# A change to a kernel

A Trainium2 kernel in raw Bass. Each change is traced through the code before it is run; then its result is given, and at the end why.

## The inputs

The reference program's inputs, by name, type and shape:

~~~text
x: float32 [16, 128, 256]
ctx_1024: float32 [16, 128, 256]
L0_attn_Wqkv: float32 [768, 256]
L0_attn_bqkv: float32 [768]
L0_attn_gq: float32 [256]
L0_attn_gk: float32 [256]
L0_attn_Wout: float32 [256, 256]
L0_attn_bout: float32 [256]
L0_attn_gout: float32 [256]
L0_xattn_Wq: float32 [256, 256]
L0_xattn_Wk: float32 [256, 256]
L0_xattn_Wv: float32 [256, 256]
L0_xattn_Wproj: float32 [256, 256]
L0_ffn_attention_mask: float32 [4, 1, 1024, 1024]
L0_ffn_position_ids: int32 [4, 1024]
L0_ffn_router_w: float32 [256, 1]
L0_ffn_router_b: float32 [1]
L0_ffn_wq: float32 [256, 256]
L0_ffn_wk: float32 [256, 256]
L0_ffn_wv: float32 [256, 256]
L0_ffn_wo: float32 [256, 256]
L0_ffn_w1: float32 [256, 1024]
L0_ffn_w2: float32 [1024, 256]
L0_ffn_ln1: float32 [256]
L0_ffn_ln2: float32 [256]
L1_attn_w_qkv: float32 [256, 768]
L1_attn_b_qkv: float32 [768]
L1_attn_w_proj: float32 [256, 256]
L1_attn_b_proj: float32 [256]
L1_xattn_Wq: float32 [256, 256]
L1_xattn_Wk: float32 [256, 256]
L1_xattn_Wv: float32 [256, 256]
L1_xattn_Wo: float32 [256, 256]
L1_xattn_bo: float32 [256]
L1_ffn_router_w: float32 [16, 256]
L1_ffn_bias: float32 [16]
L1_ffn_gate_w: float32 [16, 256, 256]
L1_ffn_up_w: float32 [16, 256, 256]
L1_ffn_down_w: float32 [16, 256, 256]
L1_ffn_sh_gate_w: float32 [256, 512]
L1_ffn_sh_up_w: float32 [256, 512]
L1_ffn_sh_down_w: float32 [512, 256]
~~~

## The kernel

This version passes the check below. Parts that the changes do not touch are left out, as marked.

~~~python
from contextlib import ExitStack
import numpy as np
import concourse.bass as bass
from concourse import mybir
from concourse.alu_op_type import AluOpType as ALU
F32 = mybir.dt.float32
F32R = mybir.dt.float32r
BF16 = mybir.dt.bfloat16
I32 = mybir.dt.int32
ACT = mybir.ActivationFunctionType
AX = mybir.AxisListType
P = 128
B = 16
D = 256
KC = D // P
H = 16
# ... lines 17 to 22 left out
NW = P + HH
# ... lines 24 to 27 left out
S = SEL * TSEQ
F0 = 1024
FC = F0 // P
XW = D + 2
E = 16
# ... lines 33 to 39 left out
NY = 2
SR, YR, UR = 8, 4, 8
GROUPS, TOPG, TOPK = 4, 2, 4
EPG = E // GROUPS
MOE_SCALE = 2.5
RMS_EPS = 1.1920929e-07
LIN_EPS = 1e-06
FFN_EPS = 1e-06
LN_EPS = 1e-05
NEG = -1e30
FAR = -3e38
BIG = 3e38
MAGIC = 1.5 * 2.0 ** 23
PI = float(np.pi)
def layout(*fields):
    at, where = 0, {}
    for name, width in fields:
        where[name] = slice(at, at + width)
        at += width
    return where, at
# ... lines 60 to 66 stand in the diff
SPARSE, N_SPARSE = layout(("tri", P), ("ones", P), ("slotno", NSLOT), ("thr", TMAX), ("upto", E * E))
def constants():
    c = np.zeros((P, N_CONST), np.float32)
    p = np.arange(P)[:, None]
    j = np.arange(P)[None, :]
    c[:, CONST["ident"]] = p == j
    c[:, CONST["causal"]] = np.where(j <= p, 0.0, NEG)
    c[:, CONST["before"]] = j < p
    c[:, CONST["blocks"]] = p // HD == j // HD
    c[:, CONST["heads"]] = p // HD == np.arange(HH)[None, :]
    c[:, CONST["quads"]] = p // HD % QH == np.arange(QH)[None, :]
    c[:, CONST["pairs"]] = p // HD % 2 == np.arange(2)[None, :]
    inv = (1.0 / np.float32(10000.0) ** (np.arange(0, HD, 2, dtype=np.float32) / HD)).astype(np.float32)
    angle = np.arange(P, dtype=np.float32)[:, None] * inv[None, :]
    c[:, CONST["cos"]] = np.tile(np.repeat(np.cos(angle), 2, axis=1), (1, H))
    sine = np.stack([-np.sin(angle), np.sin(angle)], axis=-1).reshape(P, HD)
    c[:, CONST["sin"]] = np.tile(sine, (1, H))
    c[:, CONST["slots"]] = j
    c[:, CONST["seqslot"]] = (np.arange(B) % TSEQ)[None, :] * SEL
    c[:S, CONST["apart"]] = np.where(p[:S] // SEL == j[:, :S] // SEL, 0.0, FAR)
    c[:, CONST["invfreq"]] = inv
    c[:, CONST["key"]] = E - np.arange(E)
    c[:, CONST["half"]] = -0.5
    c[:, CONST["ln_eps"]] = LN_EPS
    c[:, CONST["rms_eps"]] = RMS_EPS
# ... lines 92 to 115 left out
class Turn:
    def __init__(self, b, p, half):
        self.b, self.p, self.half = b, p, half
        self.peeled = isinstance(b, int)
def turn(b):
    return Turn(b, b % 2, b // 2)
class Step:
    def __init__(self, sem, n, round=0, turns=B, tiles=0):
        self.sem, self.n, self.round, self.turns, self.tiles = sem, n, round, turns, tiles
    def again(self, round):
        return Step(self.sem, self.n, round, self.turns, self.tiles)
    def at(self, t, k, back=0):
# ... lines 128 to 132 left out
def wait(eng, step, t, k, back=0):
    if t.peeled and t.b + step.turns * step.round < back:
        return
    eng.wait_ge(step.sem, step.at(t, k, back))
def wait_end(eng, step):
    eng.wait_ge(step.sem, step.end())
def pipelined(eng, stages, start=0, stop=B, peel=0):
    deepest = max(lag for _, lag in stages)
    first = start + max(deepest + deepest % 2 + 2, peel)
    def iteration(i):
        for stage, lag in stages:
            if start <= i - lag < stop:
                stage(turn(i - lag))
    for i in range(start, first):
        iteration(i)
    with eng.Fori(first // 2, stop // 2) as j:
        for u in (0, 1):
            for stage, lag in stages:
                b = u - lag
                stage(Turn(2 * j + b, b % 2, j + b // 2))
    for i in range(stop, stop + deepest):
        iteration(i)
class Slot:
    def __init__(self, b, r, j):
        self.b, self.r, self.j = b, r, j
        self.p = r % 2
        self.peeled = isinstance(b, int)
    def ring(self, n, back=0):
        return (self.r - back) % n
    def lap(self, n, back=0):
# ... lines 163 to 177 left out
def chained(eng, rounds):
    deepest = max(lag for _, lag in rounds[0])
    total = B * len(rounds)
    for i in range(total + deepest):
        for k, (_, lag) in enumerate(rounds[0]):
            b = i - lag
            if 0 <= b < total and rounds[b // B][k][0] is not None:
                rounds[b // B][k][0](turn(b % B))
def build(nc, a):
    out = a["out"]
    with ExitStack() as ctx:
        def sb(name, shape, dt=F32):
            return ctx.enter_context(nc.sbuf_tensor(name, shape, dt))
        def sem(name):
            return ctx.enter_context(nc.semaphore(name))
        def step(name, n, turns=B, tiles=0):
            return Step(sem(name), n, 0, turns, tiles)
        bank = [ctx.enter_context(nc.psum_tensor(f"bank{i}", [P, 512], F32)) for i in range(8)]
        X = sb("X", [P, B, XW])
        const = sb("const", [P, N_CONST])
# ... lines 198 to 205 left out
        bn = [sb(f"bn{i}", [P, 6]) for i in range(2)]
        mv = [sb(f"mv{i}", [P, 2]) for i in range(2)]
# ... lines 208 to 210 left out
        def c(name, n=P):
            return const[0:n, CONST[name]]
        def row(name, n=P):
            return rows[0:n, ROWS[name]]
        ident = c("ident")
        ARENA, PLAIN, LATE = 42248, 14600, 14600
        with nc.sbuf_tensor("arena", [P, ARENA], F32) as arena:
# ... lines 218 to 220 left out
        class Carve:
            def __init__(self, at):
                self.at = at
            def __call__(self, *shape):
                n = int(np.prod(shape))
                self.at += self.at % 2
                view = arena[:, self.at:self.at + n]
                self.at += n
                assert self.at <= ARENA, self.at
                if len(shape) == 2:
                    view = view.rearrange("p (a b) -> p a b", b=shape[1])
                if len(shape) == 3:
                    view = view.rearrange("p (a b c) -> p a b c", b=shape[1], c=shape[2])
                return view
        A = Carve(0)
        a_w = A(KC, 3 * D)
        a_wout = A(KC, D)
        a_cos = A(2 * D)
# ... lines 239 to 247 stand in the diff
        a_kv = [A(KC, NW) for _ in range(2)]
        a_fT = [A(KC, P) for _ in range(2)]
        a_den = [A(KC, HH) for _ in range(2)]
        a_rden = [A(KC, HH) for _ in range(2)]
# ... lines 252 to 259 stand in the diff
        b_wp = A(KC, D)
        b_A = A(KC, D)
        b_B = A(KC, D)
        b_qT = [A(KC, P) for _ in range(2)]
        b_v = [A(D) for _ in range(2)]
        b_s = [A(P) for _ in range(2)]
        b_nmax = [A(1) for _ in range(2)]
        b_p = [A(P) for _ in range(2)]
        b_sum = [A(1) for _ in range(2)]
        b_rsum = [A(1) for _ in range(2)]
        b_pT = [A(P) for _ in range(2)]
        c_wqkv = A(KC, 3 * D)
        c_wo = A(KC, D)
        c_w1 = A(KC, F0)
        c_w2 = A(FC, D)
        c_mask = A(4, P)
        c_posi = A(4)
        c_rw = A(KC, P)
# ... lines 278 to 280 left out
        A = Carve(0)
# ... lines 282 to 305 left out
        A = Carve(weights_end)
# ... lines 307 to 313 left out
        A = Carve(0)
# ... lines 315 to 329 left out
        A = Carve(max(A.at, 13954))
# ... lines 331 to 333 left out
        A = Carve(PLAIN)
# ... lines 335 to 339 left out
        A = Carve(0)
# ... lines 341 to 356 left out
        A = Carve(B * KC * P)
        s_x = [A(GW) for _ in range(SR)]
        s_y = [A(D) for _ in range(YR)]
        A = Carve(0)
        t_bn, t_mv = A(B, 6), A(B, 2)
        t_std, t_rstd, t_off, t_shift = A(B), A(B), A(B), A(B)
        A = Carve(LATE)
# ... lines 364 to 386 left out
        l_fc = sem("l_fc")
        l_w = [sem("l_w_early"), sem("l_w_late")]
        l_sc = [sem(f"l_sc{i}") for i in range(3)]
        l_hs = [sem("l_hs0"), sem("l_hs1")]
        l_sx = [sem(f"l_sx{i}") for i in range(SR)]
        l_sy = [sem(f"l_sy{i}") for i in range(YR)]
        s_out = sem("s_out")
        t_add, t_bns, t_var, t_pow, t_neg, t_out = (sem(f"t_{name}") for name in ("add", "bns", "var", "pow", "neg", "out"))
        a_tab = sem("a_tab")
        copied = step("copied", 1)
        turned = step("turned", 1)
        xt_done = step("xt_done", 1)
        stats = step("stats", 2)
        rstd = step("rstd", 2)
        normed = step("normed", 1)
        a_qkp = step("a_qkp", 1)
        a_vp = step("a_vp", 1)
# ... lines 404 to 410 stand in the diff
        a_relu = step("a_relu", 2)
        a_kvp = step("a_kvp", 1)
        a_fTp = step("a_fTp", 1)
        a_kvm = step("a_kvm", 2)
        a_fTc = step("a_fTc", 1)
        a_nd = step("a_nd", 1)
        a_div = step("a_div", 3)
        a_atp = step("a_atp", 1)
        a_atc = step("a_atc", 1)
# ... lines 420 to 426 stand in the diff
        b_qp = step("b_qp", 1)
        b_vp = step("b_vp", 1)
        b_qc = step("b_qc", 1)
        b_vc = step("b_vc", 1)
        b_sp = step("b_sp", 1)
        b_max = step("b_max", 1)
        b_exp = step("b_exp", 1)
        b_pTp = step("b_pTp", 1)
        b_pTc = step("b_pTc", 2)
        b_yp = step("b_yp", 1)
        b_y = step("b_y", 1)
        c_prep = sem("c_prep")
        c_wp = step("c_wp", 1)
        c_wc = step("c_wc", 1)
        c_cnt = step("c_cnt", 4)
        c_kept = step("c_kept", 1)
        c_hot = step("c_hot", 1)
# ... lines 444 to 511 left out
        A_, B_, D_, E_, C_ = range(5)
# ... lines 513 to 517 left out
        def hold(eng):
            eng.sem_inc(held, 1)
        @block.sync
        def _(sp):
# ... lines 522 to 524 left out
            def load_ctx_b(t):
                if not t.peeled or t.b >= 2:
# ... lines 527 to 531 left out
            def load_ctx_e(t):
                vp = d_vp.again(1)
                if not t.peeled or t.b >= 2:
# ... lines 535 to 538 left out
            load_x(turn(0))
            load_x(turn(1))
            sp.dma_start(const[:], a["const"]).then_inc(l_const, 16)
            load_x(turn(2))
            sp.dma_start(X[:, :, 0:D], a["x"].rearrange("b p d -> p b d")).then_inc(l_x, 16)
            load_x(turn(3))
# ... lines 545 to 548 left out
            load_x(turn(4))
            sp.dma_start(c_wqkv, a["c_wqkv"]).then_inc(l_cw, 16)
            sp.dma_start(c_wo, a["c_wo"]).then_inc(l_cw, 16)
            load_x(turn(5))
            sp.dma_start(c_w1, a["c_w1"]).then_inc(l_cw, 16)
            load_x(turn(6))
            sp.dma_start(c_w2, a["c_w2"]).then_inc(l_cw, 16)
            load_x(turn(7))
# ... lines 557 to 563 left out
            load_ctx_b(turn(0))
            load_ctx_b(turn(1))
# ... lines 566 to 580 left out
            for b in range(5):
                load_ctx_e(turn(b))
            wait_end(sp, d_op.again(0))
            sp.wait_ge(l_fill, 16 * 4)
            for b in range(5, B):
                load_ctx_e(turn(b))
# ... lines 587 to 591 left out
            for b in range(B):
                wait(sp, h_yc, turn(b), 1)
# ... lines 594 to 596 left out
            def load_slot(t):
                if not t.peeled or t.b >= SR:
# ... lines 599 to 601 left out
                load_slot(Slot(i, i, 0))
            wait_end(sp, q_dp)
            for i in range(YR):
                sp.wait_ge(l_sy[i], 16 * ((NSLOT + YR - 1 - i) // YR))
            token_rows = ys[0:NY * B * P, :].rearrange("(b p f) d -> p b f d", p=P, f=NY)
            for i in range(SR):
                sp.dma_start(t_y[:, 2 * i:2 * i + 2], token_rows[:, 2 * i:2 * i + 2]).then_inc(l_sx[i], 16)
            for b in range(B):
                sp.wait_ge(t_out, b + 1)
                sp.dma_start(out[b], t_y[:, b, 1, :]).then_inc(s_out, 16)
            sp.wait_ge(s_out, 16 * B)
        @block.gpsimd
        def _(pool):
            def copy_x(round, before):
                step_ = copied.again(XT[round])
                def stage(t):
                    wait(pool, c_normed if before == C_ else normed.again(before), t, 1)
                    wait(pool, turned.again(XT[round]), t, 1, back=2)
# ... lines 620 to 626 stand in the diff
                    pool.tensor_tensor(lr[t.p][:, 0:1], mv[t.p][:, 1:2], c("ln_eps"), ALU.add).then_inc(rs.sem, 1)
                    wait(pool, rs, t, 1)
                    pool.tensor_tensor(lr[t.p][:, 1:2], lr[t.p][:, 0:1], c("half")[:, 0:1], ALU.pow).then_inc(rs.sem, 1)
                return stage
            pool.wait_ge(l_const, 16)
            def a_swap_(t):
                wait(pool, a_qkb, t, 1)
                wait(pool, a_rope, t, 1, back=2)
                q = a_qk[t.p].rearrange("p (n two) -> p n two", two=2)
                s_ = a_sin.rearrange("p (n two) -> p n two", two=2)
                o = a_sw[t.p].rearrange("p (n two) -> p n two", two=2)
                if t.peeled and t.b == 0:
                    pool.wait_ge(a_tab, 6)
                pool.tensor_tensor(o[:, :, 0], q[:, :, 1], s_[:, :, 0], ALU.mult).then_inc(a_swap.sem, 1)
                pool.tensor_tensor(o[:, :, 1], q[:, :, 0], s_[:, :, 1], ALU.mult).then_inc(a_swap.sem, 1)
            def a_turn_(t):
# ... lines 643 to 661 stand in the diff
                pool.tensor_copy(c_counts[:, t.b, :], c_small[t.p]).then_inc(c_kept.sem, 1)
            pipelined(pool, [(copy_x(C_, B_), 0), (c_kept_, 4)])
            for k in (0, 2):
                if k:
                    for g in range(TILES):
                        for r in range(NQ):
                            pool.wait_ge(d_max.sem, d_max.tile(g, 2 * r + 2))
                            v = c_S[g][0:S, QH * r:QH * (r + 1), :]
                            pool.tensor_tensor(v, v, c_mx[g][0:S, QH * r:QH * (r + 1)].unsqueeze(2)
                                               .to_broadcast([S, QH, S]), ALU.subtract).then_inc(c_sub, 1)
                for g in range(TILES):
                    pool.wait_ge(c_act, stage_at(0 if k == 0 else 5, g))
                    pool.tensor_scalar(c_st[g][0:S, 1 + k:2 + k], c_st[g][0:S, k:k + 1], FFN_EPS, None,
                                       ALU.add).then_inc(c_pool, 1)
                    pool.wait_ge(c_pool, 2 * (k // 2 * TILES + g) + 1)
                    pool.tensor_tensor(c_st[g][0:S, 4 + k:5 + k], c_st[g][0:S, 1 + k:2 + k], c("half", S)[:, 0:1],
                                       ALU.pow).then_inc(c_pool, 1)
            def c_power_(t):
                wait(pool, c_stats, t, 2)
                wait(pool, c_normed, t, 1, back=2)
                pool.tensor_tensor(c_lr[t.p][:, 0:1], c_mv[t.p][:, 1:2], c("ln_eps"), ALU.add).then_inc(c_rstd.sem, 1)
                wait(pool, c_rstd, t, 1)
                pool.tensor_tensor(c_lr[t.p][:, 1:2], c_lr[t.p][:, 0:1], c("half")[:, 0:1], ALU.pow)\
                    .then_inc(c_rstd.sem, 1)
            def c_final_(t):
                wait(pool, c_rstd, t, 2)
                pool.tensor_scalar(X[:, t.b, 0:D], cy[t.p], c_mv[t.p][:, 0:1], c_lr[t.p][:, 1:2],
                                   ALU.subtract, ALU.mult).then_inc(c_normed.sem, 1)
            rounds = []
            for n, round in enumerate((D_, E_)):
# ... lines 692 to 698 left out
                def d_xb_(t, n=n, round=round):
                    wait(pool, c_normed if n == 0 else normed.again(D_), t, 1)
                    wait(pool, d_y.again(n), t, 1, back=2)
                    hold(pool)
                    pool.tensor_tensor(d_xb[t.p], X[:, t.b, 0:D], row("bproj" if n == 0 else "bo"),
                                       ALU.add).then_inc(d_xbc.sem, 1)
                rounds.append([(copy_x(round, C_ if n == 0 else D_), 2), (c_power_ if n == 0 else None, 1),
                               (c_final_ if n == 0 else None, 1), (d_xb_, 5), (d_kx_, 3), (ln_power(round), 6)])
            chained(pool, rounds)
            wait(pool, f_tp, turn(0), 1)
# ... lines 709 to 714 left out
            for b in range(B):
# ... lines 716 to 722 left out
                wait(pool, f_stg, turn(b), 1)
                pool.wait_ge(f_tail.sem, 3 + 2 * (b + 1))
                for k in range(TOPK):
                    pool.indirect_dma_start(grid, bass.IndirectOffsetOnAxis(ap=f_to[:, b, k:k + 1], axis=0),
                                            f_sg[i][:, k, :], None).then_inc(l_sc[i], 16)
            def q_scatter_(t):
                half = t.b % NY
                if t.b >= NY:
                    pool.wait_ge(l_sy[t.ring(YR, NY)], 16 * (t.lap(YR, NY) + 1))
                wait(pool, q_yc, t, 1)
                hold(pool)
                number = s_x[t.ring(SR)].bitcast(I32)[:, D + 1 + half:D + 2 + half]
                pool.indirect_dma_start(ys, bass.IndirectOffsetOnAxis(ap=number, axis=0), s_y[t.ring(YR)], None,
                                        compute_op=ALU.add).then_inc(l_sy[t.ring(YR)], 16)
            for i in range(2):
                pool.wait_ge(l_hs[i], 16 * (B // 2))
            for i in range(NSLOT):
                q_scatter_(Slot(i, i, 0))
            for b in range(0, B, 2):
                pair = slice(b, b + 2)
                pool.wait_ge(t_var, b + 2)
# ... lines 744 to 750 stand in the diff
        def _(pe):
            def turn_x(round, o=bank[0]):
                tu = turned.again(XT[round])
                def stage(t):
                    wait(pe, copied.again(XT[round]), t, 1)
                    wait(pe, xt_done.again(XT[round]), t, 1, back=1)
                    for k in range(KC):
                        m = pe.transpose(o[:, k * P:(k + 1) * P], xs[t.p][:, k * P:(k + 1) * P], ident)
                    m.then_inc(tu.sem, 1)
                return stage
            def product(o, lhs, rhs):
                n = len(lhs)
                for k in range(n):
                    m = pe.matmul(o, lhs[k], rhs[k], start=k == 0, stop=k == n - 1)
                return m
            def split_product(o, lhs, rhs, last=True):
                n = len(lhs)
                for k in range(n):
# ... lines 769 to 776 left out
            def a_qkp_(t):
                pe.wait_ge(l_inT[t.p], 16 * (t.half + 1))
# ... lines 779 to 785 left out
            def a_kv_(t):
                if t.peeled and t.b == 0:
                    pe.wait_ge(l_const, 16)
                wait(pe, a_relu, t, 2)
# ... lines 790 to 809 left out
            def a_op_(t):
                if t.peeled and t.b == 0:
# ... lines 812 to 816 left out
            pipelined(pe, [(a_nd_, 4), (a_kv_, 3), (a_qkp_, 0), (a_atp_, 4), (a_vp_, 1), (a_op_, 4)])
# ... lines 818 to 824 left out
            def b_q_(t):
                wait(pe, xt_done.again(XT[B_]), t, 1)
                wait(pe, b_qc, t, 1, back=1)
                if t.peeled and t.b == 0:
# ... lines 829 to 833 left out
            def b_v_(t):
                pe.wait_ge(l_inT[t.p], 16 * (B // 2 + t.half + 1))
# ... lines 836 to 838 left out
            def b_s_(t):
                pe.wait_ge(l_inT[t.p], 16 * (B // 2 + t.half + 1))
                wait(pe, b_qc, t, 1)
                wait(pe, b_max, t, 1, back=1)
                if t.peeled and t.b == 0:
# ... lines 844 to 846 left out
            def b_pT_(t):
                wait(pe, b_exp, t, 1)
                wait(pe, b_pTc, t, 2, back=1)
                if t.peeled and t.b == 0:
                    wait_end(pe, a_fTc)
                pe.transpose(bank[4][:, 0:P], b_p[t.p], ident).then_inc(b_pTp.sem, 1)
            def b_y_(t):
# ... lines 854 to 856 left out
                if t.peeled and t.b == 0:
                    wait_end(pe, a_div)
                pe.matmul(bank[5][:, 0:D], b_pT[t.p], b_v[t.p], start=True, stop=True).then_inc(b_yp.sem, 1)
            pipelined(pe, [(b_pT_, 3), (b_s_, 2), (turn_x(B_), 0), (b_q_, 1), (b_v_, 2), (b_y_, 3)])
            def c_w_(t):
                wait(pe, xt_done.again(XT[C_]), t, 1)
                wait(pe, c_wc, t, 1, back=1)
                if t.peeled and t.b == 0:
# ... lines 865 to 868 left out
            pipelined(pe, [(turn_x(C_), 0), (c_w_, 1)])
            def c_gather_(g):
                def stage(t):
                    first, last = t.peeled and t.b == TSEQ * g, t.peeled and t.b == TSEQ * (g + 1) - 1
# ... lines 873 to 875 left out
                    m = 3 if not t.peeled else min(t.b, 3)
# ... lines 877 to 882 left out
                    pe.matmul(bank[2 + 4 * g][0:S, 0:XW], c_E[t.p][:, 0:S], X[:, t.b, :],
                              start=first, stop=last).then_inc(c_gp.sem, 1)
                return stage
            def c_masks_(g):
                def stage(t):
                    first, last = t.peeled and t.b == TSEQ * g, t.peeled and t.b == TSEQ * (g + 1) - 1
# ... lines 889 to 892 left out
            for g in range(TILES):
                pipelined(pe, [(c_masks_(g), 2), (c_gather_(g), 1)], TSEQ * g, TSEQ * (g + 1), peel=4)
            pe.wait_ge(l_cw, 96)
            tiles = [(g, turn(g)) for g in range(TILES)]
# ... lines 897 to 1004 left out
            for n, round in enumerate((D_, E_)):
                def weight(i, n=n):
                    return d_w[n][:, :, i * D:(i + 1) * D]
                def d_turn_(t, n=n, round=round):
                    wait(pe, d_qkc.again(n), t, 4, back=1)
                    if n == 0 and t.b + 2 < B:
                        wait(pe, c_y, turn(t.b + 2), 1)
                    turn_x(round, o=bank[1])(t)
                def d_proj_(t, n=n, round=round, weight=weight):
                    wait(pe, xt_done.again(XT[round]), t, 1)
                    wait(pe, d_qkc.again(n), t, 4, back=1)
                    if t.peeled and t.b == 0:
# ... lines 1017 to 1023 left out
                    if n == 1:
                        pe.wait_ge(l_inT[t.p], 16 * (2 * (B // 2) + t.half + 1))
# ... lines 1026 to 1092 left out
            def f_turn_(b):
                wait(pe, normed.again(E_), turn(b), 1)
                wait(pe, f_xt, turn(b), 1, back=2)
                for k in range(KC):
                    m = pe.transpose(bank[b % 2][:, k * P:(k + 1) * P],
                                     X[:, b, k * P:(k + 1) * P], ident)
                m.then_inc(f_tp.sem, 1)
            def f_lg_(b):
                wait(pe, f_xt, turn(b), 1)
                wait(pe, f_lc, turn(b), 1, back=2)
# ... lines 1103 to 1127 left out
            for i in range(B + 2):
                if i < B:
                    h_up_(turn(i))
                if 0 <= i - 1 < B:
                    h_turn_(turn(i - 1))
                if 0 <= i - 2 < B:
                    h_down_(turn(i - 2))
# ... lines 1135 to 1147 left out
            def q_up_(t):
# ... lines 1149 to 1151 left out
                if t.peeled and t.b == 0:
# ... lines 1153 to 1161 left out
            def q_down_(t):
# ... lines 1163 to 1165 left out
                if t.peeled and t.b == 0:
# ... lines 1167 to 1173 left out
        def _(act):
            act.dma_start(a_w, a["a_w"]).then_inc(l_aw, 16)
            first = ROWS["gk"].stop
            act.dma_start(rows[:, 0:first], a["rows"][0:first].partition_broadcast(P)).then_inc(l_rows, 16)
            act.dma_start(a_wout, a["a_wout"]).then_inc(l_awo, 16)
            act.dma_start(rows[:, first:], a["rows"][first:].partition_broadcast(P)).then_inc(l_rest, 16)
            act.dma_start(cols[:], a["cols"]).then_inc(l_rest, 16)
            def copy_xT(round, before, reader, src=bank[0]):
                xd = xt_done.again(XT[round])
                def stage(t):
                    wait(act, turned.again(XT[round]), t, 1)
                    if t.peeled and t.b < 2:
                        if round == E_:
                            wait(act, before, t, 1, back=2)
                        elif before is not None:
                            wait_end(act, before)
                    else:
                        wait(act, reader, t, 1, back=2)
                    act.copy(xT[t.p][:], src[:, 0:D].rearrange("p (k t) -> p k t", k=KC)).then_inc(xd.sem, 1)
# ... lines 1193 to 1210 stand in the diff
                act.copy(a_fT[t.p], bank[4][:, 0:D].rearrange("p (k t) -> p k t", k=KC)).then_inc(a_fTc.sem, 1)
            def a_atc_(t):
                wait(act, a_atp, t, 1)
                wait(act, a_op, t, 1, back=2)
# ... lines 1215 to 1224 stand in the diff
            act.copy(b_B, bank[2][:].rearrange("p (k n) -> p k n", k=KC)).then_inc(b_folded.sem, 1)
            def b_qc_(t):
                wait(act, b_qp, t, 1)
                wait(act, b_sp, t, 1, back=2)
                act.copy(b_qT[t.p], bank[1][:, 0:D].rearrange("p (k t) -> p k t", k=KC)).then_inc(b_qc.sem, 1)
            def b_exp_(t):
                wait(act, b_max, t, 1)
                wait(act, b_pTp, t, 1, back=2)
                wait(act, b_pTc, t, 1, back=2)
                act.activation(b_p[t.p], b_s[t.p], ACT.Exp, bias=b_nmax[t.p], scale=-1.0,
                               accum_out=b_sum[t.p]).then_inc(b_exp.sem, 1)
            pipelined(act, [(copy_xT(B_, None, b_qp), 0), (b_qc_, 1), (b_exp_, 2)])
            def c_U_(t):
                wait(act, c_Up, t, 1)
                wait(act, c_mp, t, 1, back=2)
                act.copy(c_U[t.p][:, 0:S], bank[3][:, 0:S]).then_inc(c_Uc.sem, 1)
                wait(act, c_ETp, t, 1)
                act.copy(c_ET[0:S, t.b, :], bank[5][0:S, 0:P]).then_inc(c_ETc.sem, 1)
            def c_wc_(t):
                wait(act, c_wp, t, 1)
                wait(act, c_cnt, t, 4, back=2)
                act.activation(c_wr[t.p], bank[1][:, 0:P], ACT.Identity, bias=row("router_b")).then_inc(c_wc.sem, 1)
            pipelined(act, [(copy_xT(C_, b_qp, c_wp), 0), (c_wc_, 1)])
            pipelined(act, [(c_U_, 0)])
            tiles = range(TILES)
            for g in tiles:
                act.wait_ge(c_dve, stage_at(0, g))
                act.activation(c_sqs[g][0:S, 0, :], c_sel[g][0:S, 0:D], ACT.Square, scale=D ** -0.5,
                               accum_out=c_st[g][0:S, 0:1]).then_inc(c_act, 1)
# ... lines 1254 to 1291 left out
            for g in tiles:
                act.wait_ge(c_dve, stage_at(5, g))
                act.activation(c_sqs[g][0:S, 1, :], c_x1[g][0:S], ACT.Square, scale=D ** -0.5, accum_out=c_st[g][0:S, 2:3])\
# ... lines 1295 to 1306 left out
            for n, round in enumerate((D_, E_)):
                def d_qkc_(t, n=n):
# ... lines 1309 to 1312 left out
                    for k in range(KC):
                        act.activation(d_kT[t.p][:, k, :], bank[1][:, D + k * P:D + (k + 1) * P], ACT.Identity,
                                       bias=cols[:, KC + k:KC + k + 1] if n == 0 else 0.0).then_inc(qk.sem, 1)
                    for k in range(KC):
                        act.activation(d_qT[t.p][:, k, :], bank[1][:, k * P:(k + 1) * P], ACT.Identity, scale=SCALE,
                                       bias=d_bq[:, k:k + 1] if n == 0 else 0.0).then_inc(qk.sem, 1)
# ... lines 1319 to 1345 left out
            for b in range(B):
                wait(act, f_tp, turn(b), 1)
# ... lines 1348 to 1351 left out
            def f_stage_(b):
                if b >= 3:
                    act.wait_ge(l_sc[b % 3], 64 * (b // 3))
                act.copy(f_sg[b % 3][:, :, 0:D], X[:, b:b + 1, 0:D].to_broadcast([P, 4, D])).then_inc(f_stg.sem, 1)
# ... lines 1356 to 1367 left out
            for i in range(B + 1):
                if i < B:
                    h_silu_(turn(i))
                if i >= 1:
                    h_back_(turn(i - 1))
# ... lines 1373 to 1394 left out
            for b in range(B):
                act.wait_ge(t_neg, b + 1)
                act.activation(t_y[:, b, 1, :], t_y[:, b, 0, :], ACT.Identity, scale=t_rstd[:, b:b + 1],
                               bias=t_shift[:, b:b + 1]).then_inc(t_out, 1)
        @block.vector
        def _(dve):
            def ln_stats(round):
                def stage(t):
                    ln_bn(round)(t)
                    ln_aggr(round)(t)
                return stage
            def ln_bn(round):
                def stage(t):
                    if round == A_:
                        wait(dve, a_y, t, 2)
                    dve.bn_stats(bn[t.p][:], y[t.p][:]).then_inc(stats.sem, 1)
                return stage
# ... lines 1412 to 1432 stand in the diff
            dve.memset(f_fill, 0.0).then_inc(f_filled, 1)
            dve.wait_ge(l_rows, 16)
            for i, gain in enumerate(("gq", "gk")):
                sl = slice(i * D, (i + 1) * D)
                dve.tensor_tensor(a_cos[:, sl], c("cos"), row(gain), ALU.mult).then_inc(a_tab, 1)
                pairs = lambda v: v.rearrange("p (n two) -> p n two", two=2)
                for z in range(2):
                    dve.tensor_tensor(pairs(a_sin[:, sl])[:, :, z], pairs(c("sin"))[:, :, z],
                                      pairs(row(gain))[:, :, 1 - z], ALU.mult).then_inc(a_tab, 1)
            dve.wait_ge(a_tab, 6)
            def a_qkb_(t):
                wait(dve, a_qkp, t, 1)
                wait(dve, a_swap, t, 2, back=2)
                wait(dve, a_sq, t, 2, back=2)
                wait(dve, a_turn, t, 1, back=2)
                dve.tensor_tensor(a_qk[t.p], bank[1][:], row("bqkv")[:, 0:2 * D], ALU.add).then_inc(a_qkb.sem, 1)
            def a_vb_(t):
                wait(dve, a_vp, t, 1)
                wait(dve, a_kvp, t, 1, back=2)
                dve.tensor_tensor(a_v[t.p][:, :, 0:P], bank[2][:, 0:D].rearrange("p (k n) -> p k n", k=KC),
                                  row("bqkv")[:, 2 * D:3 * D].rearrange("p (k n) -> p k n", k=KC), ALU.add)\
                   .then_inc(a_vb.sem, 1)
            def a_rope_(t):
# ... lines 1456 to 1458 left out
            def a_kvm_(t):
# ... lines 1460 to 1466 left out
            def a_div_(t):
                wait(dve, a_nd, t, 1)
                wait(dve, a_atp, t, 1, back=2)
                nd = bank[5][:, 0:KC * NW].rearrange("p (k n) -> p k n", k=KC)
                dve.tensor_scalar(a_den[t.p], nd[:, :, P:NW], LIN_EPS, None, ALU.add).then_inc(a_div.sem, 1)
                wait(dve, a_div, t, 1)
                dve.reciprocal(a_rden[t.p], a_den[t.p]).then_inc(a_div.sem, 1)
                wait(dve, a_div, t, 2)
                dve.tensor_tensor(a_at[t.p].rearrange("p (k h d) -> p k h d", k=KC, h=HH),
                                  nd[:, :, 0:P].rearrange("p k (h d) -> p k h d", h=HH),
                                  a_rden[t.p].unsqueeze(3).to_broadcast([P, KC, HH, HD]), ALU.mult)\
                   .then_inc(a_div.sem, 1)
            def a_ob_(t):
                if t.peeled and t.b == 0:
                    dve.wait_ge(l_rest, 32)
                wait(dve, a_op, t, 1)
                wait(dve, a_osq, t, 1, back=2)
# ... lines 1484 to 1500 stand in the diff
                dve.tensor_copy(b_v[t.p], bank[2][:, 0:D]).then_inc(b_vc.sem, 1)
            def b_max_(t):
                wait(dve, b_sp, t, 1)
                wait(dve, b_exp, t, 1, back=2)
                hold(dve)
                dve.tensor_tensor_reduce(b_s[t.p], bank[3][:, 0:P], c("causal"), -1.0, BIG, ALU.add, ALU.min,
                                         b_nmax[t.p]).then_inc(b_max.sem, 1)
            def b_pTc_(t):
                wait(dve, b_exp, t, 1)
                wait(dve, b_y, t, 1, back=2)
                dve.reciprocal(b_rsum[t.p], b_sum[t.p]).then_inc(b_pTc.sem, 1)
                wait(dve, b_pTp, t, 1)
                wait(dve, b_yp, t, 1, back=2)
                dve.tensor_copy(b_pT[t.p], bank[4][:, 0:P]).then_inc(b_pTc.sem, 1)
            def b_y_(t):
                wait(dve, b_yp, t, 1)
                wait(dve, b_pTc, t, 1)
                wait(dve, normed.again(B_), t, 1, back=2)
                dve.scalar_tensor_tensor(out=y[t.p][:], in0=bank[5][:, 0:D], scalar=b_rsum[t.p],
                                         in1=X[:, t.b, 0:D], op0=ALU.mult, op1=ALU.add).then_inc(b_y.sem, 1)
                wait(dve, b_y, t, 1)
                ln_stats(B_)(t)
            pipelined(dve, [(b_y_, 4), (b_pTc_, 3), (b_max_, 2), (ln_final(B_), 4), (b_vc_, 2)])
# ... lines 1524 to 1526 left out
            dve.tensor_copy(X[:, 0:3, D + 1:D + 2], c_posi.bitcast(I32)[:, 0:3].unsqueeze(2)).then_inc(c_prep, 1)
            dve.tensor_copy(X[:, 3:B, D + 1:D + 2],
                            c_posi.bitcast(I32)[:, 3:4].unsqueeze(2).to_broadcast([P, B - 3, 1])).then_inc(c_prep, 1)
            def c_cnt_(t):
# ... lines 1531 to 1537 left out
                dve.tensor_scalar(c_cmp[t.p][:, 1, :], w, col, 0.0, ALU.is_gt, ALU.add,
                                  accum_out=gt).then_inc(c_cnt.sem, 1)
                dve.tensor_scalar(c_cmp[t.p][:, 2, :], w, col, 0.0, ALU.is_ge, ALU.add,
                                  accum_out=ge).then_inc(c_cnt.sem, 1)
                dve.scalar_tensor_tensor(out=c_cmp[t.p][:, 3, :], in0=w, scalar=col, in1=c("before"),
                                         op0=ALU.is_equal, op1=ALU.mult, accum_out=tie)\
                   .then_inc(c_cnt.sem, 1)
            pipelined(dve, [(c_cnt_, 0)])
# ... lines 1546 to 1557 left out
            chain(dve.tensor_copy(X[:, :, D:D + 1], c_counts[:, :, 0:1]))
# ... lines 1559 to 1563 left out
            pipelined(dve, [(c_hot_, 0)])
# ... lines 1565 to 1569 left out
            for g in tiles:
                wait(dve, c_gp, turn(TSEQ * (g + 1) - 1), 1)
                chain(dve.tensor_copy(c_sel[g][0:S], bank[2 + 4 * g][0:S, 0:XW]))
                wait(dve, c_mp, turn(TSEQ * (g + 1) - 1), 1)
                done(dve.tensor_tensor(c_msk[g][0:S], bank[4 + 3 * g][0:S, 0:S], c("apart", S), ALU.add))
            for g in tiles:
                dve.wait_ge(c_pool, 2 * g + 2)
                done(dve.scalar_tensor_tensor(out=c_hn[g][0:S], in0=c_sel[g][0:S, 0:D], scalar=c_st[g][0:S, 4:5],
                                              in1=row("ln1", S), op0=ALU.mult, op1=ALU.mult))
            two_pi = [6.28125, 1.93500518798828125e-3, 3.0199159819e-7]
            for g in tiles:
                f, nf, r, r2, ov = (c_ang[g][0:S, i, :] for i in range(5))
                chain(dve.tensor_scalar(f, c("invfreq", S), c_sel[g][0:S, D + 1:D + 2], None, ALU.mult))
# ... lines 1583 to 1613 left out
            for g in tiles:
                for r in range(NQ):
# ... lines 1616 to 1621 left out
                    dve.tensor_reduce(c_mx[g][0:S, QH * r:QH * (r + 1)], c_S[g][0:S, QH * r:QH * (r + 1), :], AX.X,
# ... lines 1623 to 1633 left out
            for g in tiles:
                dve.wait_ge(c_pool, 2 * (TILES + g) + 2)
                done(dve.scalar_tensor_tensor(out=c_hn[g][0:S], in0=c_x1[g][0:S], scalar=c_st[g][0:S, 6:7],
                                              in1=row("ln2", S), op0=ALU.mult, op1=ALU.mult))
# ... lines 1638 to 1643 left out
            def c_y_(t):
                wait(dve, c_sp, t, 1)
                wait(dve, c_normed, t, 1, back=2)
                dve.scalar_tensor_tensor(out=cy[t.p], in0=X[:, t.b, 0:D], scalar=keep1[:, t.b:t.b + 1],
# ... lines 1648 to 1651 left out
            def c_aggr_(t):
                wait(dve, c_rstd, t, 1, back=2)
                wait(dve, c_stats, t, 1)
                hold(dve)
                dve.bn_aggr(c_mv[t.p], c_bn[t.p]).then_inc(c_stats.sem, 1)
# ... lines 1657 to 1660 left out
            for n, round in enumerate((D_, E_)):
                def d_vc_(t, n=n):
# ... lines 1663 to 1666 left out
                    if n == 0:
                        dve.tensor_tensor(o, v, row("bv").rearrange("p (h d) -> p h d", h=H), ALU.add)\
# ... lines 1669 to 1671 left out
                def d_max_(r, n=n):
                    dm = d_max.again(n)
                    def stage(t):
# ... lines 1675 to 1677 left out
                        dve.tensor_reduce(mx, s_, AX.X, ALU.max).then_inc(dm.sem, 1)
# ... lines 1679 to 1692 left out
                def d_y_(t, n=n, round=round):
                    wait(dve, d_op.again(n), t, 1)
                    wait(dve, d_xbc.again(n), t, 1)
                    wait(dve, normed.again(round), t, 1, back=2)
# ... lines 1697 to 1699 left out
                rounds.append([(d_div_, 6), (d_max_(0), 4), (c_y_ if n == 0 else None, 0), (d_max_(1), 4),
                               (c_bn_ if n == 0 else None, 0), (d_max_(2), 4), (c_aggr_ if n == 0 else None, 0),
                               (d_y_, 6), (d_max_(3), 4), (d_vc_, 3), (ln_final(round), 6)])
            chained(dve, rounds)
            for b in range(B):
                wait(dve, f_lp, turn(b), 1)
# ... lines 1706 to 1712 left out
            def h_y_(t):
                wait(dve, h_dp, t, 1)
                if t.b >= 2:
                    dve.wait_ge(l_hs[t.p], 16 * t.half)
                dve.tensor_tensor(xs[t.p][:], bank[6 + t.p][:, 0:D], X[:, t.b, 0:D], ALU.add).then_inc(h_yc.sem, 1)
            def shared(i):
                if i < B:
                    h_mul_(turn(i))
                if 0 <= i - 2 < B:
                    h_y_(turn(i - 2))
# ... lines 1723 to 1730 left out
            route(dve.tensor_tensor(f_s, f_sc, row("ebias").unsqueeze(1).to_broadcast([P, B, E]), ALU.add))
# ... lines 1732 to 1738 left out
            route(dve.tensor_reduce(gs, f_pair, AX.X, ALU.max))
# ... lines 1740 to 1750 left out
            route(dve.tensor_reduce(gm, f_c1, AX.X, ALU.add))
# ... lines 1752 to 1756 left out
            key = c("key").unsqueeze(1).to_broadcast([P, B, E])
            flat = lambda v: v.rearrange("p b e -> p (b e)")
            over_e = lambda v: v.unsqueeze(2).to_broadcast([P, B, E])
            for n in range(TOPK):
                eq = f_eq[n]
                route(dve.tensor_reduce(f_m, f_v, AX.X, ALU.max))
                route(dve.tensor_tensor(eq, f_v, over_e(f_m), ALU.is_equal))
                route(dve.tensor_tensor(eq, eq, key, ALU.mult))
                route(dve.tensor_reduce(f_m, eq, AX.X, ALU.max))
                route(dve.tensor_tensor(eq, key, over_e(f_m), ALU.is_equal))
# ... lines 1767 to 1773 left out
                route(dve.tensor_reduce(f_w4[:, :, n], f_tmp, AX.X, ALU.add))
# ... lines 1775 to 1781 left out
            route(dve.tensor_reduce(f_m, f_w4, AX.X, ALU.add))
# ... lines 1783 to 1792 left out
            route(dve.tensor_reduce(f_tot, square, AX.X, ALU.add))
            route(dve.tensor_tensor(square, fc("upto").rearrange("p (e x) -> p e x", x=E),
                                    f_tot.unsqueeze(1).to_broadcast([P, E, E]), ALU.mult))
            route(dve.tensor_reduce(f_cum, square, AX.X, ALU.add))
# ... lines 1797 to 1803 left out
            for n in range(TOPK):
                m = dve.tensor_reduce(f_dst[:, n, :], f_eq[n], AX.X, ALU.add)
# ... lines 1806 to 1812 left out
            route(dve.tensor_reduce(f_sn, passed, AX.X, ALU.add))
# ... lines 1814 to 1822 left out
            def q_y_(t):
                wait(dve, q_dp, t, 1)
                if not t.peeled or t.b >= YR:
# ... lines 1826 to 1834 left out
            def t_aggr_(b):
                dve.wait_ge(t_bns, b + 1)
                dve.bn_aggr(t_mv[:, b, :], t_bn[:, b, :]).then_inc(t_var, 1)
            def t_shift_(b):
                pair = slice(b, b + 2)
                dve.wait_ge(t_pow, 3 * b // 2 + 3)
                dve.tensor_scalar(t_shift[:, pair], t_off[:, pair], -1.0, None, ALU.mult).then_inc(t_neg, 2)
# ... lines 1842 to 1855 left out
def kernel(x, ctx_1024, L0_attn_Wqkv, L0_attn_bqkv, L0_attn_gq, L0_attn_gk, L0_attn_Wout, L0_attn_bout, L0_attn_gout,
# ... lines 1857 to 1878 left out
    arrays = {
# ... lines 1880 to 1882 left out
        "const": constants(),
# ... lines 1884 to 1920 left out
~~~

## The check

Each version is built for the chip and then run in the instruction-level simulator with its race detector on. The run must end, and the outputs must be finite and agree with the reference within bounds. A version can fail by a data race, a semaphore race, a deadlock, NaN or inf, wrong values, a read of memory that it has not written, or a refusal by the build. The simulator fills memory that was never written with NaN and refuses most reads of bytes that still belong to an earlier tile.

## Change 1, to the kernel above

~~~diff
--- before.py
+++ after.py
@@ -60,7 +60,7 @@
 CONST, N_CONST = layout(("ident", P), ("causal", P), ("before", P), ("blocks", P), ("heads", HH), ("quads", QH),
                         ("pairs", 2),
                         ("cos", D), ("sin", D), ("slots", P), ("seqslot", B), ("apart", S),
-                        ("invfreq", 8), ("key", E), ("half", 2), ("ln_eps", 1), ("rms_eps", 2))
+                        ("invfreq", 8), ("key", E), ("half", 4), ("ln_eps", 1), ("rms_eps", 3))
 ROWS, N_ROWS = layout(("bqkv", 3 * D), ("gq", D), ("gk", D), ("bout", D), ("gout", D), ("ln1", D),
                       ("ln2", D), ("bv", D), ("bproj", D), ("bo", D), ("router_b", 1), ("ebias", E))
 COLS, N_COLS = layout(("bqk", 2 * KC), ("router_w", KC))
@@ -239,9 +239,9 @@
         a_sin = A(2 * D)
         a_qk = [A(2 * D) for _ in range(2)]
         a_v = [A(KC, VW) for _ in range(2)]
-        a_ms = [A(2) for _ in range(2)]
+        a_var = [A(5) for _ in range(2)]
         a_sqs = [A(3, D) for _ in range(2)]
-        a_r = [A(2) for _ in range(2)]
+        a_pw = [A(5) for _ in range(2)]
         a_u = [A(2 * D) for _ in range(2)]
         a_sw = [A(2 * D) for _ in range(2)]
         a_f = [A(2 * D) for _ in range(2)]
@@ -252,8 +252,6 @@
         a_at = [A(D) for _ in range(2)]
         a_atT = [A(KC, P) for _ in range(2)]
         a_o = [A(D) for _ in range(2)]
-        a_oms = [A(1) for _ in range(2)]
-        a_or = [A(2) for _ in range(2)]
         b_wq = A(KC, D)
         b_wk = A(KC, D)
         b_wv = A(KC, D)
@@ -404,7 +402,8 @@
         a_qkb = step("a_qkb", 1)
         a_vb = step("a_vb", 1)
         a_sq = step("a_sq", 2)
-        a_rms = step("a_rms", 2)
+        a_pow = step("a_pow", 3)
+        a_ready = sem("a_ready")
         a_swap = step("a_swap", 2)
         a_turn = step("a_turn", 1)
         a_rope = step("a_rope", 1)
@@ -420,7 +419,6 @@
         a_op = step("a_op", 1)
         a_ob = step("a_ob", 1)
         a_osq = step("a_osq", 1)
-        a_orms = step("a_orms", 2)
         a_y = step("a_y", 2)
         b_fold = step("b_fold", 2, 1)
         b_folded = step("b_folded", 2, 1)
@@ -620,7 +618,7 @@
                     pool.tensor_copy(xs[t.p][:], X[:, t.b, 0:D]).then_inc(step_.sem, 1)
                 return stage
             def ln_power(round):
-                st, rs, nd = stats.again(round), rstd.again(round), normed.again(round)
+                st, rs, nd = stats.again(round), rstd.again(round - 1), normed.again(round)
                 def stage(t):
                     wait(pool, st, t, 2)
                     wait(pool, nd, t, 1, back=2)
@@ -643,19 +641,31 @@
                 wait(pool, a_qkb, t, 1)
                 wait(pool, a_relu, t, 2, back=2)
                 pool.tensor_tensor(a_u[t.p], a_qk[t.p], a_cos, ALU.mult).then_inc(a_turn.sem, 1)
-            def a_rms_(t):
-                wait(pool, a_sq, t, 2)
-                wait(pool, a_relu, t, 2, back=2)
-                pool.tensor_tensor(a_ms[t.p], a_ms[t.p], c("rms_eps"), ALU.add).then_inc(a_rms.sem, 1)
-                wait(pool, a_rms, t, 1)
-                pool.tensor_tensor(a_r[t.p], a_ms[t.p], c("half"), ALU.pow).then_inc(a_rms.sem, 1)
-            def a_orms_(t):
-                wait(pool, a_osq, t, 1)
-                wait(pool, a_y, t, 1, back=2)
-                pool.tensor_tensor(a_or[t.p][:, 0:1], a_oms[t.p], c("rms_eps")[:, 0:1], ALU.add).then_inc(a_orms.sem, 1)
-                wait(pool, a_orms, t, 1)
-                pool.tensor_tensor(a_or[t.p][:, 1:2], a_or[t.p][:, 0:1], c("half")[:, 0:1], ALU.pow).then_inc(a_orms.sem, 1)
-            pipelined(pool, [(ln_power(A_), 6), (a_orms_, 5), (a_swap_, 1), (a_turn_, 1), (a_rms_, 1)])
+            def a_power_(t):
+                if not t.peeled or t.b < B:
+                    wait(pool, a_sq, t, 2)
+                    wait(pool, a_relu, t, 2, back=2)
+                else:
+                    wait_end(pool, a_relu)
+                if not t.peeled or t.b < B + 4:
+                    wait(pool, a_osq, t, 1, back=4)
+                    wait(pool, a_y, t, 1, back=6)
+                else:
+                    wait_end(pool, a_y)
+                wait(pool, stats, t, 2, back=6)
+                wait(pool, normed, t, 1, back=8)
+                if t.peeled and t.b == 0:
+                    pool.wait_ge(a_ready, 1)
+                pool.tensor_tensor(a_var[t.p][:, 1:5], a_var[t.p][:, 1:5], eps, ALU.add).then_inc(a_pow.sem, 1)
+                wait(pool, a_pow, t, 1)
+                pool.tensor_tensor(a_pw[t.p][:, 1:5], a_var[t.p][:, 1:5], c("half"), ALU.pow).then_inc(a_pow.sem, 1)
+                wait(pool, a_pow, t, 2)
+                pool.tensor_scalar(a_pw[t.p][:, 0:1], a_var[t.p][:, 0:1], a_pw[t.p][:, 1:2], -1.0,
+                                   ALU.mult, ALU.mult).then_inc(a_pow.sem, 1)
+            eps = const[:, CONST["ln_eps"].start:CONST["rms_eps"].stop]
+            pipelined(pool, [(a_swap_, 1), (a_turn_, 1), (a_power_, 1)], peel=10)
+            for b in range(B, B + 6):
+                a_power_(turn(b))
             pipelined(pool, [(copy_x(B_, A_), 0), (ln_power(B_), 5)])
             def c_kept_(t):
                 wait(pool, c_cnt, t, 4)
@@ -744,7 +754,7 @@
                 pool.tensor_tensor(t_std[:, pair], t_mv[:, pair, 1], c("ln_eps").to_broadcast([P, 2]), ALU.add)\
                     .then_inc(t_pow, 1)
                 pool.wait_ge(t_pow, 3 * b // 2 + 1)
-                pool.tensor_tensor(t_rstd[:, pair], t_std[:, pair], c("half"), ALU.pow).then_inc(t_pow, 1)
+                pool.tensor_tensor(t_rstd[:, pair], t_std[:, pair], c("half")[:, 0:2], ALU.pow).then_inc(t_pow, 1)
                 pool.wait_ge(t_pow, 3 * b // 2 + 2)
                 pool.tensor_tensor(t_off[:, pair], t_mv[:, pair, 0], t_rstd[:, pair], ALU.mult).then_inc(t_pow, 1)
         @block.tensor
@@ -1193,18 +1203,18 @@
                 return stage
             def a_sq_(t):
                 wait(act, a_qkb, t, 1)
-                wait(act, a_rms, t, 2, back=2)
+                wait(act, a_pow, t, 1, back=2)
                 for i in range(2):
                     act.activation(a_sqs[t.p][:, i, :], a_qk[t.p][:, i * D:(i + 1) * D], ACT.Square, scale=D ** -0.5,
-                                   accum_out=a_ms[t.p][:, i:i + 1]).then_inc(a_sq.sem, 1)
+                                   accum_out=a_var[t.p][:, 3 + i:4 + i]).then_inc(a_sq.sem, 1)
             def a_relu_(t):
                 wait(act, a_rope, t, 1)
-                wait(act, a_rms, t, 2)
+                wait(act, a_pow, t, 2)
                 wait(act, a_kvp, t, 1, back=2)
                 wait(act, a_fTp, t, 1, back=2)
                 for i in range(2):
                     act.activation(a_f[t.p][:, i * D:(i + 1) * D], a_u[t.p][:, i * D:(i + 1) * D], ACT.Relu,
-                                   scale=a_r[t.p][:, i:i + 1]).then_inc(a_relu.sem, 1)
+                                   scale=a_pw[t.p][:, 3 + i:4 + i]).then_inc(a_relu.sem, 1)
             def a_fTc_(t):
                 wait(act, a_fTp, t, 1)
                 wait(act, a_nd, t, 1, back=2)
@@ -1215,10 +1225,14 @@
                 act.copy(a_atT[t.p], bank[6][:, 0:D].rearrange("p (k t) -> p k t", k=KC)).then_inc(a_atc.sem, 1)
             def a_osq_(t):
                 wait(act, a_ob, t, 1)
-                wait(act, a_orms, t, 1, back=2)
+                wait(act, a_pow, t, 1, back=-2)
                 act.activation(a_sqs[t.p][:, 2, :], a_o[t.p], ACT.Square, scale=D ** -0.5,
-                               accum_out=a_oms[t.p]).then_inc(a_osq.sem, 1)
-            pipelined(act, [(a_osq_, 5), (a_fTc_, 3), (a_sq_, 1), (a_relu_, 2), (a_atc_, 4)])
+                               accum_out=a_var[t.p][:, 2:3]).then_inc(a_osq.sem, 1)
+            def a_final_(t):
+                wait(act, a_pow, t, 3, back=-6)
+                act.activation(X[:, t.b, 0:D], y[t.p][:], ACT.Identity, scale=a_pw[t.p][:, 1:2],
+                               bias=a_pw[t.p][:, 0:1]).then_inc(normed.sem, 1)
+            pipelined(act, [(a_final_, 8), (a_osq_, 5), (a_fTc_, 3), (a_sq_, 1), (a_relu_, 2), (a_atc_, 4)])
             act.wait_ge(b_fold.sem, 1)
             act.mul(b_A, bank[1][:].rearrange("p (k n) -> p k n", k=KC), SCALE).then_inc(b_folded.sem, 1)
             act.wait_ge(b_fold.sem, 2)
@@ -1412,21 +1426,27 @@
             def ln_aggr(round):
                 st = stats.again(round)
                 def stage(t):
-                    wait(dve, rstd.again(round), t, 1, back=2)
+                    if round == A_:
+                        wait(dve, a_pow, t, 1, back=-4)
+                    else:
+                        wait(dve, rstd.again(round - 1), t, 1, back=2)
                     wait(dve, st, t, 1)
                     hold(dve)
-                    dve.bn_aggr(mv[t.p][:], bn[t.p][:]).then_inc(st.sem, 1)
+                    dve.bn_aggr(a_var[t.p][:, 0:2] if round == A_ else mv[t.p][:], bn[t.p][:]).then_inc(st.sem, 1)
                 return stage
             def ln_final(round, to=None):
                 nd = normed.again(round)
                 def stage(t):
-                    wait(dve, rstd.again(round), t, 2)
+                    wait(dve, rstd.again(round - 1), t, 2)
                     o = X[:, t.b, 0:D] if to is None else to(t)
                     dve.tensor_scalar(o, y[t.p][:], mv[t.p][:, 0:1], lr[t.p][:, 1:2], ALU.subtract, ALU.mult)\
                        .then_inc(nd.sem, 1)
                 return stage
             for i in range(2):
                 dve.memset(a_v[i][:, :, P:VW], 1.0)
+            for i in range(2):
+                m = dve.memset(a_var[i], 1.0)
+            m.then_inc(a_ready, 1)
             dve.wait_ge(l_const, 16)
             dve.tensor_copy(ident_bf[:], ident)
             dve.tensor_copy(causal_bf[:], c("causal"))
@@ -1484,17 +1504,17 @@
                 wait(dve, a_y, t, 1, back=2)
                 dve.tensor_tensor(a_o[t.p], bank[7][:, 0:D], row("bout"), ALU.add).then_inc(a_ob.sem, 1)
             def a_y_(t):
-                wait(dve, a_orms, t, 2)
+                wait(dve, a_pow, t, 2, back=-4)
                 wait(dve, normed, t, 1, back=2)
-                dve.scalar_tensor_tensor(out=y[t.p][:], in0=a_o[t.p], scalar=a_or[t.p][:, 1:2], in1=row("gout"),
+                dve.scalar_tensor_tensor(out=y[t.p][:], in0=a_o[t.p], scalar=a_pw[t.p][:, 2:3], in1=row("gout"),
                                          op0=ALU.mult, op1=ALU.mult).then_inc(a_y.sem, 1)
             def a_sum_(t):
                 if t.peeled and t.b == 0:
                     dve.wait_ge(l_x, 16)
                 wait(dve, a_y, t, 1)
                 dve.tensor_tensor(y[t.p][:], y[t.p][:], X[:, t.b, 0:D], ALU.add).then_inc(a_y.sem, 1)
-            pipelined(dve, [(a_ob_, 5), (ln_aggr(A_), 6), (a_div_, 4), (a_kvm_, 3), (ln_final(A_), 6),
-                            (a_rope_, 2), (a_y_, 5), (a_qkb_, 0), (a_sum_, 5), (a_vb_, 1), (ln_bn(A_), 5)])
+            pipelined(dve, [(a_ob_, 5), (ln_aggr(A_), 7), (a_div_, 4), (a_kvm_, 3),
+                            (a_rope_, 2), (a_y_, 6), (a_qkb_, 0), (a_sum_, 6), (a_vb_, 1), (ln_bn(A_), 6)])
             def b_vc_(t):
                 wait(dve, b_vp, t, 1)
                 wait(dve, b_yp, t, 1, back=2)
~~~

### Trace

1. The diff in order.
 - Constants: "half" grows 2→4 and "rms_eps" 2→3.
 - Arena: `a_ms`, `a_r`, `a_oms`, `a_or` give way to `a_var` and `a_pw`, five columns, two slots each.
 - Semaphores: `a_rms` and `a_orms` go; `a_pow` (3 per turn) and `a_ready` come.
 - Pool: `ln_power` uses rstd round−1; `a_rms_`, `a_orms_` and `ln_power(A_)` become `a_power_`, with six extra turns; `t_rstd` takes `c("half")[:, 0:2]`.
 - ScalarE: `a_sq_`, `a_relu_` and `a_osq_` move to the new buffers; `a_final_` writes X and increments `normed`.
 - VectorE: `ln_aggr(A_)` writes `a_var[:, 0:2]`; `ln_final(A_)` goes; memsets are added; lags of `ln_aggr`, `a_y_`, `a_sum_`, `ln_bn` grow by one.

2. Shapes. `eps` spans ln_eps (1) plus rms_eps (3), which is four columns against `a_var[:, 1:5]`: column 1 is the LN variance, 2 the output mean square, 3 and 4 q and k. "half" is four wide and the `t_rstd` use is cut to two. GpSimd touches SBUF only. The arena grows by about a dozen floats per partition; the shapes match.

3. Which blocks does one turn serve? `a_power_(t)` waits `a_sq(t)`, `a_osq(t-4)` and `stats(t-6)`; all have t's parity, hence one slot. Consumers agree: `a_relu_` takes a_pow(t)≥2, `a_y_` back=-4, `a_final_` back=-6. Turns 16 to 21 finish osq through block 15 (turn 19) and LN through block 15 (turn 21).

4. First reads. At turn 0 columns 0 to 2 hold 1.0 from the memset; `a_ready` guards the Pool read, and `a_sq_(0)` follows VectorE's memset through `a_qkb`. No uninitialised read appears, and 1.0 keeps the power finite.

5. Peeling. Pool has peel=10, so the first looped turn is b=9, past back=8. ScalarE's deepest lag 8 gives first=10; VectorE's 7 also gives 10. Every skipped wait falls in a peeled trip.

6. Is `a_pw` overwritten early? Columns 3,4 wait `a_relu(t-2)`, column 2 waits `a_y(t-6)`, columns 0,1 wait `normed(t-8)`, exactly the preceding same-slot readers. The tail uses `wait_end`. That holds.

7. Does `a_sq_(t)` overwrite columns 3,4 while the second Pool instruction of `a_power_(t-2)` reads them? Its wait asks only a_pow(t-2)≥1. On ScalarE `a_relu_(t-2)` stands in iteration t, before `a_sq_(t)` in t+1, and waits a_pow(t-2)≥2. Closed there.

8. The same question for `a_osq_(t)`, column 2, waiting a_pow(t+2)≥1. In iteration t+5 ScalarE has passed `a_relu_(t+2)`, which needs ≥2. For blocks 14 and 15 no such relu exists, but `a_final_(11)` and `a_final_(12)` lead iterations 19 and 20 and wait a_pow(17) and a_pow(18)≥3. Closed.

9. Does `ln_aggr(A_)(t)` overwrite column 0 while the third instruction of `a_power_(t+4)` reads `a_var[t.p][:, 0:1]`? The wait is `wait(dve, a_pow, t, 1, back=-4)`, the count after the first instruction; the third read finishes only at 3. For a middle block t=6: `a_y_(6)`, an iteration earlier on VectorE, waits normed(4); `a_final_(4)` waited a_pow(10)≥3, and a_power_(10) is the turn in question. Closed for t≥2.

10. For t=0 the helper is absent: in `a_y_(0)` the normed wait with back=2 is skipped, since 0<2. VectorE has then seen a_pow(4)≥2, value 14, from `a_y_(0)`. `ln_aggr(0)` in iteration 7 asks for 13. The third Pool instruction also starts at 14 and reads `a_var[0][:, 0:1]`; `bn_aggr` writes `a_var[0][:, 0:2]`.

11. Does another path order them? Iteration 6 has `a_qkb_(6)`, waiting a_swap(4) and a_turn(4), both ahead of `a_power_(4)` on Pool. A wait on a_swap(5) would help, but block 5's rope follows `ln_aggr(0)` in the list. `a_ob_(2)` depends on `a_op(2)`: TensorE by then has `a_kv_(3)`, hence a_pow(3), and `a_atc_(2)` on ScalarE follows `a_relu_(4)` at a_pow(4)≥2 only. `a_final_(0)` comes in ScalarE's iteration 8 and needs stats(0). No printed path carries a_pow(4)=15. Block 1 with `a_power_(5)` is the same. The value read is unused junk, so only the ordering fails, not the result.

12. Semaphore `normed` now has two producers. VectorE's first round-B increment follows `b_exp_(0)`, which stands after `a_final_(15)` on ScalarE; the Trainium skill describes that queue as strict FIFO. Closed. `rstd` rounds become 0,1,2 for B, D, E consistently, and `mv` and `lr` have no round-A users left.

13. Deadlock: `a_y_(t)` in VectorE iteration t+6 needs `a_osq_(t)`, stats(t-2) from iteration t+5, and normed(t-4) from ScalarE iteration t+4. All are earlier; no cycle.

14. Forecast: numbers and progress look sound. The one fault is the unordered read and write of `a_var` column 0 in the first two blocks, present on every schedule as a missing order though far apart in time. A detector that reasons by ordering should report a data race.

Verdict before the run: it fails with a data race (chance of passing: 30 in 100).

### Result

The version failed with a data race.

~~~text
RaceCondition: Single-core race (core 0)
WRITE(arena) without proper synchronization with prior op READ(arena) which is Pool instruction #35, but this WRITE is only synchronized with Pool instructions through #34.
Prior Instruction I-498 :  PL TensorScalarPtr wait:S[a_pow]>=14 out=[dt.float32@arena_set+6164:[[42248, 128], [1, 1]]] in=[dt.float32@arena_set+4616:[[42248, 128], [1, 1]], dt.float32@arena_set+6165:[[42248, 128], [1, 1]], -1] op0=AluOpType.mult reverse0=False op1=AluOpType.mult reverse1=False apply_transpose=False is_tensor_scalar_addr=False is_scalar_tensor_tensor=False is_tensor_tensor_scan=False negate_second_output=False  update:S[a_pow]++1
Current Instruction I-10564 : DVE BNStatsAggregate out=[dt.float32@arena_set+4616:[[42248, 128], [1, 2]]] in=[dt.float32@bn0_set:[[6, 128], [1, 6]]]  update:S[stats]++1
~~~

## Trying a fix

Step 10 found it: I-498 (Pool #35, a_pow>=14) reads offset 4616, column 0 of a_var[0], in a_power_(4), and I-10564 is ln_aggr(0)'s bn_aggr, ordered only through #34. The repair must make ln_aggr(A_) wait for the third count, 15.

~~~diff
--- before.py
+++ after.py
@@ -1428,5 +1428,5 @@
                 def stage(t):
                     if round == A_:
-                        wait(dve, a_pow, t, 1, back=-4)
+                        wait(dve, a_pow, t, 3, back=-4)
                     else:
                         wait(dve, rstd.again(round - 1), t, 1, back=2)
~~~

Count 15 orders bn_aggr of block 0 after the last read of column 0; 18 does so for block 1. The awaited turn t+4 needs only stats(t-2), normed(t-4) and earlier work, so no cycle appears. Columns 2 to 4 stay covered by a_relu_ and a_final_ waits. The remaining risk is a second fault that the detector had not reached, in left-out lines or in later rounds with their renumbered rstd; passing is more likely than not. Chance of passing: 82 in 100.

The patched version passed the check.

The run confirms that waiting for the third increment ends the race and that no second fault shows in the check; the patched version was not run on a chip. The patch cures the fault. It gives up only the overlap of `bn_aggr` with Pool's third instruction in blocks 0 and 1, since step 9's path already ordered later blocks. No other printed place needs mending.

## Why change 1 failed

The rule, from the message: a write must be ordered after an earlier instruction's read of the same bytes. Before the change, Pool's first instruction in `ln_power(A_)` was its only read of `mv`; the second read `lr`. So count 1 of `rstd` was enough for `ln_aggr`.

By the code a chip would not be harmed by this pair. `a_power_(4)` uses column 0 only to fill `a_pw[0][:, 0:1]`, which `a_power_(6)` rewrites before `a_final_(0)` reads it.

The trace in hindsight. The forecast of a data race was right. Step 10 decided it, and step 11 made it firm by finding no other path that carries 15; its remark that the value is unused also holds.

One side count is false. Step 2 says the arena grows by "about a dozen floats". With the even rounding in `Carve`, the removed buffers took 16 and the new ones take 24, so growth is 8; the printed offsets 4616 and 6164 bear out 12 for the two `a_var` slots. The verdict does not rest on it.

The failing run names block 0 alone. Block 1 has the same gap by the code, and the patched version, whose one wait serves both blocks, passed.

To carry over. When a change adds a last instruction to a producer's turn, check that every later write to its inputs is ordered after that instruction's read, by a wait for its increment or by another path, and test the first blocks separately, where a later-block wait that supplied the order is skipped.
